# A change to a kernel

A Trainium2 kernel in raw Bass. Each change is traced through the code before it is run; then its result is given, and at the end why.

## The inputs

From the reference program:

~~~python
kernel_name = 'mk_conv_preact_d2_conv_nchw256_r2_909901'
_drawn_inputs = setup_inputs
def setup_inputs(seed: int=0):
    np.random.seed(seed)
    _w = jnp.asarray
    def _rec_inputs():
        import jax
        import jax.numpy as jnp
        _gk = jax.random.key(seed)
        x = -0.000125 + 0.9999 * jax.random.normal(jax.random.fold_in(_gk, 1), (2, 128, 128, 128), jnp.float32)
        return x
    x = _rec_inputs()
    def _L0_conv_setup():
        import jax, jax.numpy as jnp
        import numpy as np
        DIM = 128
        NUM_HEADS = 16
        WS = 8
        key = jax.random.key(seed)
        ks = jax.random.split(key, 6)
        B, C, H, W = (2, DIM, 128, 128)
        std = 1.0 / np.sqrt(C)
        x = jax.random.normal(ks[0], (B, C, H, W), dtype=jnp.float32)
        ac_w = jax.random.normal(ks[1], (C,), dtype=jnp.float32) * std
        ac_b = jax.random.normal(ks[2], (C,), dtype=jnp.float32) * 0.01
        qkv_w = jax.random.normal(ks[3], (3 * C, C), dtype=jnp.float32) * std
        proj_w = jax.random.normal(ks[4], (C, C), dtype=jnp.float32) * std
        proj_b = jax.random.normal(ks[5], (C,), dtype=jnp.float32) * 0.01
        return {'x': x, 'ac_w': ac_w, 'ac_b': ac_b, 'qkv_w': qkv_w, 'proj_w': proj_w, 'proj_b': proj_b}
    _L0_conv_all = _L0_conv_setup()
    _L0_conv_in = {k: v for k, v in _L0_conv_all.items() if k in ('ac_w', 'ac_b', 'qkv_w', 'proj_w', 'proj_b')}
    del _L0_conv_all
    def _L1_conv_setup():
        import jax, jax.numpy as jnp
        import numpy as np
        key = jax.random.key(seed)
        k1, k2, k3 = jax.random.split(key, 3)
        B, C, H, Wd = (16, 128, 56, 56)
        inp = jax.random.normal(k1, (B, C, H, Wd), dtype=jnp.float32)
        W = jax.random.normal(k2, (C, C, 3, 3), dtype=jnp.float32) / np.sqrt(C * 9)
        bias = jax.random.uniform(k3, (C, 1, 1), dtype=jnp.float32)
        return {'inp': inp, 'W': W, 'bias': bias}
    _L1_conv_all = _L1_conv_setup()
    _L1_conv_in = {k: v for k, v in _L1_conv_all.items() if k in ('W', 'bias')}
    del _L1_conv_all
    return {'x': x, 'L0_conv_ac_w': _L0_conv_in['ac_w'], 'L0_conv_ac_b': _L0_conv_in['ac_b'], 'L0_conv_qkv_w': _L0_conv_in['qkv_w'], 'L0_conv_proj_w': _L0_conv_in['proj_w'], 'L0_conv_proj_b': _L0_conv_in['proj_b'], 'L1_conv_W': _L1_conv_in['W'], 'L1_conv_bias': _L1_conv_in['bias']}
def setup_inputs(seed=0):
    import zlib
    import numpy as np
    out = dict(_drawn_inputs(seed))
    spreads = {}
    factors = {'L0_conv_ac_b': 40.345, 'L0_conv_proj_b': 5.661}
    for name, (base, spread) in spreads.items():
        noise = np.random.default_rng([zlib.crc32(name.encode()), seed]).standard_normal(out[name].shape)
        drawn = base * np.exp(spread * noise) if base else spread * noise
        out[name] = jnp.asarray(drawn.astype(out[name].dtype))
    for name, factor in factors.items():
        out[name] = (out[name] * factor).astype(out[name].dtype)
    return out
~~~

## The kernel

This version passes the check below. Parts that the changes do not touch are left out, as marked.

~~~python
from contextlib import ExitStack
import concourse.bass as bass
from concourse import mybir
F32 = mybir.dt.float32
F16 = mybir.dt.float16
ALU = mybir.AluOpType
ACT = mybir.ActivationFunctionType
AX = mybir.AxisListType
P = 128
BATCH = 2
C = 128
SIDE = 128
PIX = SIDE * SIDE
HEADS, HD, WS = 16, 8, 8
WIN = WS * WS
GROUPS, GC = 32, 4
EPS = 1e-5
UW = 8
UT = UW * WIN
UCOL = UW * WS
ACROSS = SIDE // UCOL
UNITS = PIX // UT
HG, HJ = 4, 4
PAIRS = UW // 2
PARTS = 3
ROWS = HJ * HD * PARTS
MROWS = 2 * HJ
HP = HEADS // 2
VC = 4 * HD
BUFS = 3
G_MAX = 6.0
PAIR_MAX = 4096.0
# ... lines 33 to 35 left out
CROWS = 8
CUNITS = SIDE // CROWS
HALO = CROWS + 2
WIDE = SIDE + 2
TAPS = 9
CHUNK = 4
AHEAD = 4
# ... lines 43 to 48 stand in the diff
            return ctx.enter_context(nc.sbuf_tensor(name, shape, dt))
        img = sb("img", [P, SIDE, SIDE])
        q_stack = sb("q_stack", [P, BUFS, HG, UT], F16)
        k_stack = sb("k_stack", [P, BUFS, HG, HJ, UT], F16)
        v_ext = sb("v_ext", [P, BUFS, UW, HP, VC])
# ... lines 54 to 60 left out
        ident = sb("ident", [P, P])
        share = sb("share", [P, P])
        ones = sb("ones", [2, P])
        vecs = sb("vecs", [P, 4])
        st = sb("st", [P, UNITS, 6])
        sc = sb("sc", [P, 24])
        cf = sb("cf", [P, 12])
# ... lines 68 to 76 stand in the diff
        probs = part(1024, 2 * 512).rearrange("p (s t) -> p s t", s=2)
# ... lines 78 to 88 stand in the diff
        c_out = [part(4096 + i * 1024, 1024).rearrange("p (r c) -> p r c", r=CROWS) for i in range(2)]
        raw_qkv = part(0, 384).rearrange("p (t c) -> p t c", t=3)
        raw_proj = part(384, 256).rearrange("p (a c r) -> p a c r", a=2, c=4)
        raw_conv = part(640, C * TAPS).rearrange("p (i k) -> p i k", k=TAPS)
        ps = ctx.enter_context(nc.psum_tensor("ps", [P, 8, 512], F32))
        S_B, ST_B, PV_B, GA, GB = 0, 2, 4, 6, 7
        m4 = sb("m4", [P, HJ])
        names = {}
        def sem(name, per=1):
            s = ctx.enter_context(nc.semaphore(name))
            names[name] = (s, per)
            return s
        aff_done = sem("aff_done"); gpre_done = sem("gpre_done"); g32_done = sem("g32_done")
        g_hi_done = sem("g_hi_done", 2); g_lo_done = sem("g_lo_done", 2)
        q_done = sem("q_done"); k_done = sem("k_done"); v_done = sem("v_done", 2)
# ... lines 104 to 150 stand in the diff
            with eng.Fori(0, (CUNITS - 4) // 2) as t:
                one(t * 2 + 1, 1, False, False)
                one(t * 2 + 2, 0, False, False)
            for t in range(CUNITS - 3, CUNITS):
                one(t, t % 2, False, t == CUNITS - 1)
        def key_major(row, by_window=False):
            if by_window:
                return row.rearrange("p (w k) -> p k w", w=UW)
            return row.rearrange("p (k w) -> p k w", w=UW)
        def peeled(i, k):
            return isinstance(i, int) and i == k
        def before_last(t):
            return 1 if peeled(t, CUNITS - 2) else 0
        def v_heads(bank, parity):
# ... lines 165 to 171 stand in the diff
            sp.dma_start(raw_qkv, qkv_w.rearrange("(t d) c -> d t c", t=3)).then_inc(w_in, 16)
            for a in range(2):
                sp.dma_start(raw_proj[:, a, :, 0:2 * HD], proj_w[:, a * 64:(a + 1) * 64].rearrange("o (c r) -> o c r", r=16)).then_inc(w_in, 16)
            sp.dma_start(raw_conv, conv_w.rearrange("o i h w -> o i (h w)")).then_inc(w_in, 16)
            for i, v in enumerate((ac_w, ac_b, proj_b)):
                sp.dma_start(vecs[:, i:i + 1], v.rearrange("(c a) -> c a", a=1)).then_inc(w_in, 16)
# ... lines 178 to 183 stand in the diff
                    if "B" in on:
                        d, mb = n + 2, (m + 2) % BUFS
                        after(sp, stack_in, d - 1)
                        for s in (q_lo_done, q_hi_done, k_hi_done, k_lo_done):
                            after(sp, s, d)
                        both = stackd[mb].rearrange("a r s t -> r a s t")
                        sp.dma_start(both[:, :, 0:2, :], qk[:, :, :].rearrange("p (a s) t -> p a s t", s=2)).then_inc(qk_sent, 16)
                        sp.dma_start(both[:, :, 2, :], qk[:, 1:3, :]).then_inc(qk_sent, 16)
                        after(sp, qk_sent, d)
# ... lines 193 to 198 stand in the diff
                            sp.dma_start(k_stack[n_r * j:n_r * j + n_r, mb, :, j, :], k_rows[j]).then_inc(stack_in, 16)
                    if "C" in on:
                        d, mb = n + 1, (m + 1) % BUFS
                        after(sp, m_in, d - 1)
                        after(sp, m_hi_done, d)
                        after(sp, m_lo_done, d)
                        sp.dma_start(maxd[mb], m_pair[:, :, :]).then_inc(m_sent, 16)
                        after(sp, m_sent, d)
                        after(sp, st_done, d - BUFS)
                        sp.dma_start(q_stack[ROWS:ROWS + MROWS, mb, :, :].rearrange("r g (p t) -> r (g p) t", p=PAIRS),
                                     maxd[mb].rearrange("(a j) s t -> (j s) a t", j=HJ)).then_inc(m_in, 16)
                iterations(sp, b, one)
                def conv_one(t, par, top, bottom):
                    n = t + b * CUNITS
                    row = t * CROWS
# ... lines 214 to 229 left out
        def _(pool):
# ... lines 231 to 243 left out
            g.affine_select(out=ident[:, :], in_=ident[:, :], compare_op=ALU.not_equal, fill=1.0,
                            base=0, pattern=[[-1, P]], channel_multiplier=1).then_inc(pool_set, 1)
            pool.wait_ge(pool_set, 7)
            sv = share[:, :].rearrange("p (a c) -> p a c", c=GC)
            g.affine_select(out=sv, in_=sv, compare_op=ALU.is_ge, fill=0.0,
                            base=0, pattern=[[-GC, GROUPS], [0, GC]], channel_multiplier=1).then_inc(pool_set, 1)
            pool.wait_ge(pool_set, 8)
            mv = m4[ROWS:P, :]
            g.affine_select(out=mv, in_=mv, compare_op=ALU.is_ge, fill=0.0,
                            base=0, pattern=[[-2, HJ]], channel_multiplier=1).then_inc(pool_set, 1)
            pool.wait_ge(pool_set, 9)
            g.affine_select(out=sv, in_=sv, compare_op=ALU.is_ge, fill=0.0,
                            base=GC - 1, pattern=[[GC, GROUPS], [0, GC]], channel_multiplier=-1).then_inc(pool_set, 1)
            pool.wait_ge(pool_set, 10)
            g.affine_select(out=mv, in_=mv, compare_op=ALU.is_ge, fill=0.0,
                            base=1, pattern=[[2, HJ]], channel_multiplier=-1).then_inc(pool_set, 1)
            pool.wait_ge(pool_set, 11)
            g.memset(k_stack[:, :, :, :, :].bitcast(F32), 0.0).then_inc(pool_set, 1)
# ... lines 262 to 287 stand in the diff
                    after(pool, cev_done, n)
                    g.tensor_tensor(c_out[par][:, :, :], c_out[par][:, :, :],
                                    img[:, bass.ds(t * CROWS, CROWS), :], ALU.add).then_inc(cadd_done, 1)
                conv_units(pool, b, conv_one)
        @block.scalar
        def _(act):
            a = nc.scalar
            for n in COUNTED:
                s, per = names[n]
                act.sem_inc(s, AHEAD * per)
# ... lines 298 to 300 left out
            act.wait_ge(pe_step, 3)
            a.copy(w_hi[:, :, :], ps[:, 0, 0:3 * P].rearrange("p (t d) -> p t d", t=3)).then_inc(act_step, 1)
            act.wait_ge(pe_step, 4)
            a.copy(pw[:, :, :], ps[:, 1, 0:2 * P].rearrange("p (t d) -> p t d", t=2)).then_inc(act_step, 1)
            for j in range(3):
                k0, k1 = 4 * j, min(4 * j + 4, TAPS)
                act.wait_ge(pe_step, 5 + j)
# ... lines 308 to 313 stand in the diff
                        after(act, st_done, n, w + 1)
# ... lines 315 to 347 stand in the diff
                            act.wait_ge(coef_ready, 2 * b + 1)
# ... lines 349 to 369 stand in the diff
                    n = t + b * CUNITS
                    def high(t, n, par, r0, r1):
                        after(act, conv_done, n - 2)
                        a.activation(cx_hi[par][:, r0:r1, 1:1 + SIDE], img[:, bass.ds(t * CROWS - 1 + r0, r1 - r0), :],
                                     ACT.Identity, scale=cf[:, C_SLOPE:C_SLOPE + 1], bias=cf[:, C_OFF:C_OFF + 1]).then_inc(chi_done, 1)
                    if top:
                        act.wait_ge(coef_ready, 2 * b + 2)
# ... lines 377 to 379 left out
                    for c in range(2):
                        after(act, conv_done, n, c + 1)
                        after(act, out_done, n - 2)
                        a.activation(c_out[par][:, CHUNK * c:CHUNK * c + CHUNK, :],
                                     ps[:, 2 * par + c, :].rearrange("p (r c) -> p r c", r=CHUNK), ACT.Identity,
                                     scale=ws[:, R_CONV:R_CONV + 1], bias=vecs[:, 3:4]).then_inc(cev_done, 1)
                conv_units(act, b, conv_one)
        @block.vector
        def _(dve):
            v = nc.vector
            chain = [0]
            def link(ins):
                chain[0] += 1
                ins.then_inc(dve_step, 1)
                dve.wait_ge(dve_step, chain[0])
            dve.wait_ge(w_in, 16 * 8)
            v.tensor_reduce(am[:, 0:1], raw_qkv, AX.XY, ALU.max, apply_absolute_value=True).then_inc(amax_done, 1)
            v.tensor_reduce(am[:, 1:2], raw_conv, AX.XY, ALU.max, apply_absolute_value=True).then_inc(amax_done, 1)
            dve.wait_ge(pe_step, 1)
            link(v.tensor_reduce(am[0:2, 2:3], ps[0:2, 0, 0:P], AX.X, ALU.max))
            dve.wait_ge(pool_set, 7)
            v.tensor_scalar(am[0:2, 4:6], ident[0:2, 0:2], am[0:2, 2:3], None, ALU.mult).then_inc(diag_done, 1)
            dve.wait_ge(pe_step, 2)
            link(v.tensor_scalar(am[:, 6:8], ps[:, 0, 0:2], TINY, None, ALU.max))
            link(v.reciprocal(ws[:, 6:8], am[:, 6:8]))
            for col, src, f in ((S_QKV, ws[:, 6:7], QKV_SCALE), (S_CONV, ws[:, 7:8], CONV_SCALE),
                                (R_QKV, am[:, 6:7], 1.0 / QKV_SCALE), (R_CONV, am[:, 7:8], 1.0 / CONV_SCALE)):
# ... lines 407 to 412 stand in the diff
            for i in range(UNITS):
                dve.wait_ge(x_in[i // 8], 16)
                last = v.bn_stats(st[:, i, :], flat[:, i * UT:(i + 1) * UT])
            link(last)
            def norm(k):
# ... lines 418 to 420 left out
                v.bn_aggr(sc[:, 0:2], st[:, :, :].rearrange("p u s -> p (u s)")).then_inc(aggr_done, 1)
# ... lines 422 to 425 left out
                v.tensor_tensor(dev, t1, var, ALU.add).then_inc(dev_done, 1)
                dve.wait_ge(gvar_done, k + 1)
                v.tensor_scalar(gv, ps[:, GA, 1:2], EPS, None, ALU.add).then_inc(var_done, 1)
# ... lines 429 to 436 left out
            for c in range(3):
                if c == 0:
                    dve.wait_ge(act_step, 1)
                    link(v.tensor_tensor(w_lo[:, :, :], ps[:, 0, 0:3 * P].rearrange("p (t d) -> p t d", t=3), w_hi[:, :, :], ALU.subtract))
                k0, k1 = 4 * c, min(4 * c + 4, TAPS)
# ... lines 442 to 448 stand in the diff
            for b in range(BATCH):
                gm, r, t0, t1 = norm(2 * b)
                link(v.tensor_tensor(t0, r, vecs[:, 0:1], ALU.mult))
                link(v.tensor_tensor(t1, t0, gm, ALU.mult))
                link(v.tensor_tensor(sc[:, 9:10], vecs[:, 1:2], t1, ALU.subtract))
                link(v.tensor_tensor(cf[:, A_SLOPE:A_SLOPE + 1], t0, r, ALU.mult))
                link(v.tensor_tensor(cf[:, A_OFF:A_OFF + 1], sc[:, 9:10], r, ALU.mult))
                v.tensor_copy(cf[:, A_MEAN:A_MEAN + 1], gm).then_inc(coef_ready, 1)
# ... lines 457 to 474 stand in the diff
                            if p == 0 and h == 0:
                                after(dve, mt_done, n)
                            v.tensor_reduce(m_all[:, 0, 2 * h:2 * h + 2, p, :],
                                            ps[:, S_B + h, :].rearrange("p (g j k) -> p g j k", g=2, k=WIN), AX.X,
                                            ALU.max).then_inc(max_done, 1)
# ... lines 480 to 500 stand in the diff
                        after(dve, g32_done, n + 2)
                        v.scalar_tensor_tensor(out=gpre.rearrange("p (r c) -> p r c", r=WS),
                                               in0=img[:, bass.ds(row, WS), bass.ds(col, UCOL)],
# ... lines 504 to 524 stand in the diff
                gm, r, t0, t1 = norm(2 * b + 1)
                link(v.tensor_copy(cf[:, C_SLOPE:C_SLOPE + 1], r))
                link(v.tensor_tensor(t0, gm, r, ALU.mult))
                v.tensor_scalar(cf[:, C_OFF:C_OFF + 1], t0, -1.0, None, ALU.mult).then_inc(coef_ready, 1)
                dve.wait_ge(coef_ready, 2 * b + 2)
                for buf in cx_hi + cx_lo:
                    v.memset(buf[:, :, 0:WIDE:WIDE - 1], 0.0).then_inc(pads_zero, 1)
                for buf in (cx_hi[0], cx_lo[0]):
                    v.memset(buf[:, 0, 1:1 + SIDE], 0.0).then_inc(pads_zero, 1)
                def conv_one(t, par, top, bottom):
                    n = t + b * CUNITS
                    def low(t, n, par, r0, r1):
                        rows = cx32[:, r0:r1, :]
                        after(dve, clo_done, n - 1)
                        v.tensor_scalar(rows, img[:, bass.ds(t * CROWS - 1 + r0, r1 - r0), :],
                                        cf[:, C_SLOPE:C_SLOPE + 1], cf[:, C_OFF:C_OFF + 1], ALU.mult, ALU.add).then_inc(cx_done, 1)
# ... lines 541 to 566 left out
        def _(pe):
            t_ = nc.tensor
# ... lines 569 to 594 left out
            for b in range(BATCH):
                norm(2 * b)
                def one(i, m, on):
                    n = i + b * UNITS
                    def project(which, bank, event):
                        mb = (m + 2) % BUFS
                        three(ps[:, bank, :], w_hi[:, which, :], w_lo[:, which, :],
                              g_hi[:, mb, :, 0, :], g_lo[:, mb, :, 0, :]).then_inc(event, 1)
                    def v_rows(h):
                        mb = (m + 2) % BUFS
                        bank = GA + h
                        if h == 0:
                            after(pe, q_lo_done, n + 2)
                        else:
                            after(pe, k_lo_done, n + 2)
                        for w in range(4 * h, 4 * h + 4):
                            twice = [g[:, mb, w, :, :].rearrange("p e q -> p (e q)") for g in (g_hi, g_lo)]
# ... lines 612 to 619 stand in the diff
                            after(pe, max_done, n + 1, 2 * p + h - 1)
                            for gg in range(2):
                                for w in range(2):
# ... lines 623 to 630 stand in the diff
                        after(pe, exp_done, n, w - 1)
# ... lines 632 to 639 stand in the diff
                        if w % 4 == 0:
                            after(pe, o_done, n - 1, w // 4 + 1)
                        for hp in range(HP):
                            a, c = hp // 4, hp % 4
                            col = (w % 4) * P + a * WIN
                            mm = t_.matmul(ps[32 * c:32 * c + 32, PV_B + w // 4, col:col + WIN],
                                           v_ext[:, m, w, hp, :], probs[:, w % 2, hp * WIN:(hp + 1) * WIN],
                                           start=True, stop=True)
                        mm.then_inc(pv_done, 1)
                    def output(d):
                        after(pe, o_done, d)
                        for a in range(2):
                            mm = t_.matmul(ps[:, GB, :], pw[:, a, :], o_n[:, :, a, :], start=(a == 0), stop=(a == 1))
                        mm.then_inc(proj_done, 1)
                    if "B" in on:
                        after(pe, g_hi_done, n + 2)
                        after(pe, g_lo_done, n + 2)
                        after(pe, m_lo_done, n)
# ... lines 658 to 690 stand in the diff
                    n = t + b * CUNITS
                    after(pe, chi_done, n)
                    after(pe, clo_done, n)
                    if top:
                        pe.wait_ge(pads_zero, 8 * b + 6)
                    if bottom:
                        pe.wait_ge(pads_zero, 8 * b + 8)
                    for c in range(2):
                        after(pe, cev_done, n - 2, c + 1)
                        for k in range(TAPS):
                            rows = slice(CHUNK * c + k // 3, CHUNK * c + k // 3 + CHUNK)
                            cols = slice(k % 3, k % 3 + SIDE)
                            mm = three(ps[:, 2 * par + c, :], c_hi[:, k, :], c_lo[:, k, :],
                                       cx_hi[par][:, rows, cols], cx_lo[par][:, rows, cols],
                                       first=(k == 0), last=(k == TAPS - 1))
# ... lines 706 to 726 left out
~~~

## The check

Each version is built for the chip and then run in the instruction-level simulator with its race detector on. The run must end, and the outputs must be finite and agree with the reference within bounds. A version can fail by a data race, a semaphore race, a deadlock, NaN or inf, wrong values, a read of memory that it has not written, or a refusal by the build. The simulator fills memory that was never written with NaN and refuses most reads of bytes that still belong to an earlier tile.

## Change 1, to the kernel above

~~~diff
--- before.py
+++ after.py
@@ -43,6 +43,7 @@
 def build(nc, x, ac_w, ac_b, qkv_w, proj_w, proj_b, conv_w, conv_b, out):
     stackd = nc.dram_tensor("stack_scratch", [BUFS, 2, P, PARTS, UT], F16, kind="Internal").ap()
     maxd = nc.dram_tensor("max_scratch", [BUFS, PAIRS * HEADS, 2, P], F16, kind="Internal").ap()
+    zerod = nc.dram_tensor("zero_scratch", [MROWS, HG, UT], F16, kind="Internal").ap()
     ctx = ExitStack()
     with ctx:
         def sb(name, shape, dt=F32):
@@ -68,9 +69,8 @@
         am = sb("am", [P, 8])
         ws = sb("ws", [P, 8])
         m_all = sb("m_all", [P, 2, HG, PAIRS, HJ])
-        tick = sb("tick", [P, 1])
         m_pair = sb("m_pair", [PAIRS * HEADS, 2, P], F16)
-        work = sb("work", [P, 6912])
+        work = sb("work", [P, 6656])
         def part(at, n):
             return work[:, at:at + n]
         qk = part(0, 1024).bitcast(F16).rearrange("p (s t) -> p s t", s=4)
@@ -78,11 +78,11 @@
         aff = part(2048, 512)
         gpre = part(2560, 512)
         g32 = part(3072, 512)
-        rden = part(3584, 512)
-        rsh = part(4096, 512)
+        sums = part(3584, 512)
+        guess = part(4096, 512)
+        recip = part(6144, 512)
         o_n = part(4608, 1024).rearrange("p (w a q) -> p w a q", w=UW, a=2)
         res = part(5632, 512)
-        n16 = HALO * WIDE
         cx_hi = [part(i * 652, 650).bitcast(F16).rearrange("p (r c) -> p r c", r=HALO) for i in range(2)]
         cx_lo = [part(1304 + i * 652, 650).bitcast(F16).rearrange("p (r c) -> p r c", r=HALO) for i in range(2)]
         cx32 = part(2608, HALO * SIDE).rearrange("p (r c) -> p r c", r=HALO)
@@ -104,47 +104,50 @@
         q_hi_done = sem("q_hi_done"); q_lo_done = sem("q_lo_done")
         k_hi_done = sem("k_hi_done"); k_lo_done = sem("k_lo_done")
         v_even_done = sem("v_even_done", 2); v_odd_done = sem("v_odd_done", 2)
-        qk_sent = sem("qk_sent", 32); stack_in = sem("stack_in", 80)
+        qk_sent = sem("qk_sent", 32); stack_in = sem("stack_in", 96)
         s_done = sem("s_done", 8); max_done = sem("max_done", 8)
         mt_done = sem("mt_done"); m_hi_done = sem("m_hi_done"); m_lo_done = sem("m_lo_done")
         m_sent = sem("m_sent", 16); m_in = sem("m_in", 16)
         st_done = sem("st_done", 8); exp_done = sem("exp_done", 8); pv_done = sem("pv_done", 8)
-        rden_done = sem("rden_done", 2); rsh_done = sem("rsh_done", 2); o_done = sem("o_done", 2)
+        sums_done = sem("sums_done", 2); ln_done = sem("ln_done", 2); guess_done = sem("guess_done", 2)
+        near_done = sem("near_done", 2); recip_done = sem("recip_done", 2); o_done = sem("o_done", 2)
         proj_done = sem("proj_done"); res_done = sem("res_done"); x1_done = sem("x1_done")
         bn_done = sem("bn_done")
         chi_done = sem("chi_done"); cx_done = sem("cx_done"); clo_done = sem("clo_done")
         conv_done = sem("conv_done", 2); cev_done = sem("cev_done", 2); cadd_done = sem("cadd_done")
         out_done = sem("out_done", 16); next_in = sem("next_in", 16); nbn_done = sem("nbn_done")
         settled = sem("settled")
-        w_in = sem("w_in"); x_in = [sem(f"x_in{i}") for i in range(4)]
+        zeros_out = sem("zeros_out"); w_in = sem("w_in"); x_in = [sem(f"x_in{i}") for i in range(4)]
         pool_set = sem("pool_set"); pe_step = sem("pe_step"); act_step = sem("act_step")
         dve_step = sem("dve_step"); coef_ready = sem("coef_ready"); pads_zero = sem("pads_zero")
         aggr_done = sem("aggr_done"); gmean_done = sem("gmean_done"); dev_done = sem("dev_done")
         gvar_done = sem("gvar_done"); var_done = sem("var_done"); root_done = sem("root_done")
         amax_done = sem("amax_done"); diag_done = sem("diag_done"); scaled_done = sem("scaled_done")
         COUNTED = [n for n in names if n not in (
-            "settled w_in x_in0 x_in1 x_in2 x_in3 pool_set pe_step act_step dve_step coef_ready pads_zero "
+            "settled zeros_out w_in x_in0 x_in1 x_in2 x_in3 pool_set pe_step act_step dve_step coef_ready pads_zero "
             "amax_done diag_done scaled_done aggr_done gmean_done dev_done gvar_done var_done root_done".split())]
         def after(eng, s, unit, k=None):
             name = next(n for n, (h, _) in names.items() if h is s)
             per = names[name][1]
             eng.wait_ge(s, unit * per + (AHEAD * per + (per if k is None else k)))
             if eng is nc.sync:
-                eng.sem_inc(settled, 1)
+                settle(eng)
+        def settle(eng):
+            eng.sem_inc(settled, 1)
         def pixels(u):
             return (u // ACROSS) * WS, (u % ACROSS) * UCOL
         block = ctx.enter_context(nc.Block())
         def iterations(eng, b, one):
             def active(i):
-                return {s for s, lead in (("G", 3), ("B", 2), ("C", 1), ("D", 0), ("R", -1))
+                return {s for s, lead in (("G", 3), ("B", 2), ("C", 1), ("D", 0), ("R", -1), ("X", -2))
                         if 0 <= i + lead < UNITS}
-            first, turns = 1, (UNITS - 4) // BUFS
+            first, turns = 2, (UNITS - 5) // BUFS
             for i in range(-3, first):
                 one(i, i % BUFS, active(i))
             with eng.Fori(0, turns) as t:
                 for k in range(BUFS):
                     one(t * BUFS + (first + k), (first + k) % BUFS, active(first))
-            for i in range(first + turns * BUFS, UNITS + 1):
+            for i in range(first + turns * BUFS, UNITS + 2):
                 one(i, i % BUFS, active(i))
         def conv_units(eng, b, one):
             one(0, 0, True, False)
@@ -165,7 +168,7 @@
             rows = slice(64 * parity, 64 * parity + 64)
             return ps[rows, bank, :].rearrange("p (w h e d) -> p w h e d", w=4, e=2, d=HD)[:, :, :, parity, :]
         A_SLOPE, A_OFF, A_MEAN, C_SLOPE, C_OFF = 0, 1, 2, 3, 4
-        S_QKV, S_CONV, R_QKV, R_CONV, R_EXP = 0, 1, 2, 3, 4
+        S_QKV, S_CONV, R_QKV, R_CONV, R_EXP, R_RES = 0, 1, 2, 3, 4, 5
         @block.sync
         def _(sp):
             sp.wait_ge(pool_set, 1)
@@ -178,6 +181,9 @@
             sp.dma_start(vecs[:, 3:4], conv_b.rearrange("c a b -> c (a b)")).then_inc(w_in, 16)
             for i in range(4):
                 sp.dma_start(img[:, 32 * i:32 * i + 32, :], x[0, :, 32 * i:32 * i + 32, :]).then_inc(x_in[i], 16)
+            sp.wait_ge(pool_set, 12)
+            sp.dma_start(zerod, k_stack[0:MROWS, 0, :, 0, :]).then_inc(zeros_out, 16)
+            sp.wait_ge(zeros_out, 16)
             for b in range(BATCH):
                 def one(i, m, on):
                     n = i + b * UNITS
@@ -193,6 +199,7 @@
                         after(sp, st_done, d - BUFS)
                         sp.dma_start(q_stack[0:ROWS, mb, :, :],
                                      stackd[mb, 0].rearrange("(g r) s t -> (r s) g t", g=HG)).then_inc(stack_in, 16)
+                        sp.dma_start(q_stack[ROWS:ROWS + MROWS, mb, :, :], zerod).then_inc(stack_in, 16)
                         k_rows = stackd[mb, 1].rearrange("(g j d) s t -> j (d s) g t", g=HG, j=HJ)
                         for j in range(HJ):
                             n_r = HD * PARTS
@@ -262,26 +269,35 @@
             pool.wait_ge(pool_set, 12)
             g.memset(v_ext[:, :, :, :, :], 0.0).then_inc(pool_set, 1)
             pool.wait_ge(pool_set, 13)
+            g.memset(q_stack[ROWS:P, :, :, :], 0.0).then_inc(pool_set, 1)
+            pool.wait_ge(pool_set, 14)
             ve = v_ext[:, :, :, :, :].rearrange("p m w h v -> p (m w h) v")
             g.memset(ve[0:64, :, 2 * HD:3 * HD], 1.0).then_inc(pool_set, 1)
-            pool.wait_ge(pool_set, 14)
+            pool.wait_ge(pool_set, 15)
             g.memset(ve[64:P, :, 3 * HD:4 * HD], 1.0).then_inc(pool_set, 1)
-            pool.wait_ge(pool_set, 15)
+            pool.wait_ge(pool_set, 16)
             for b in range(BATCH):
                 def one(i, m, on):
                     n = i + b * UNITS
+                    def nearness(d, h):
+                        after(pool, guess_done, d, h + 1)
+                        after(pool, o_done, d, h)
+                        g.tensor_tensor(recip, sums, guess, ALU.mult).then_inc(near_done, 1)
+                    if "X" in on:
+                        row, col = pixels(i - 2)
+                        here = img[:, bass.ds(row, WS), bass.ds(col, UCOL)]
+                        after(pool, res_done, n - 2)
+                        g.tensor_tensor(here, here, res.rearrange("p (r c) -> p r c", r=WS), ALU.add).then_inc(x1_done, 1)
                     if "R" in on:
-                        d = n - 1
-                        row, col = pixels(i - 1)
-                        here = img[:, bass.ds(row, WS), bass.ds(col, UCOL)]
-                        after(pool, res_done, d)
-                        g.tensor_tensor(here, here, res.rearrange("p (r c) -> p r c", r=WS), ALU.add).then_inc(x1_done, 1)
+                        nearness(n - 1, 1)
                     if "G" in on:
                         d, mb = n + 3, m % BUFS
                         after(pool, g_hi_done, d)
                         for e in range(2):
                             g.tensor_tensor(g_lo[:, mb, :, e, :], g32.rearrange("p (w q) -> p w q", w=UW),
                                             g_hi[:, mb, :, e, :], ALU.subtract).then_inc(g_lo_done, 1)
+                    if "D" in on:
+                        nearness(n, 0)
                 iterations(pool, b, one)
                 def conv_one(t, par, top, bottom):
                     n = t + b * CUNITS
@@ -308,6 +324,7 @@
                 a.copy(c_hi[:, k0:k1, :], ps[:, 2 + j, 0:(k1 - k0) * P].rearrange("p (t d) -> p t d", t=k1 - k0)).then_inc(act_step, 1)
             for b in range(BATCH):
                 root(2 * b)
+                act.preload_act_table_set("natural_log_exp_and_others")
                 def one(i, m, on):
                     n = i + b * UNITS
                     def exps(w):
@@ -315,33 +332,17 @@
                         after(act, pv_done, n, w - 1)
                         a.activation(probs[:, w % 2, :], ps[:, ST_B + w % 2, :], ACT.Exp,
                                      scale=ws[:, R_EXP:R_EXP + 1]).then_inc(exp_done, 1)
-                    if "B" in on:
-                        after(act, q_done, n + 2)
-                        after(act, qk_sent, n + 1)
-                        a.copy(qk[:, 1, :], ps[:, GA, :]).then_inc(q_hi_done, 1)
-                        after(act, k_done, n + 2)
-                        a.copy(key_major(qk[:, 2, :]), key_major(ps[:, GB, :], True)).then_inc(k_hi_done, 1)
-                    if "D" in on:
-                        exps(0)
-                    for h in range(2):
-                        if "B" in on:
-                            mb = (m + 2) % BUFS
-                            after(act, v_done, n + 2, h + 1)
-                            after(act, pv_done, n + 2 - BUFS)
-                            a.copy(v_ext[0:64, mb, 4 * h:4 * h + 4, :, 0:HD],
-                                   v_heads(GA + h, 0)).then_inc(v_even_done, 1)
-                        if "D" in on:
-                            exps(1 + h)
-                    if "D" in on:
-                        exps(3)
-                    if "R" in on:
-                        after(act, proj_done, n - 1)
-                        after(act, x1_done, n - 2)
-                        a.activation(res.rearrange("p (y n x) -> p n y x", y=WS, n=UW),
-                                     ps[:, GB, :].rearrange("p (n y x) -> p n y x", y=WS, n=UW), ACT.Identity,
-                                     scale=ws[:, R_QKV:R_QKV + 1], bias=vecs[:, 2:3]).then_inc(res_done, 1)
-                    if "D" in on:
-                        exps(4)
+                    def guesses(d, h):
+                        after(act, sums_done, d, h + 1)
+                        a.activation(guess, sums, ACT.Ln).then_inc(ln_done, 1)
+                        after(act, ln_done, d, h + 1)
+                        a.activation(guess, guess, ACT.Exp, scale=-1.0).then_inc(guess_done, 1)
+                    def v_even(h):
+                        mb = (m + 2) % BUFS
+                        after(act, v_done, n + 2, h + 1)
+                        after(act, pv_done, n + 2 - BUFS)
+                        a.copy(v_ext[0:64, mb, 4 * h:4 * h + 4, :, 0:HD],
+                               v_heads(GA + h, 0)).then_inc(v_even_done, 1)
                     if "G" in on:
                         row, col = pixels(i + 3)
                         if peeled(i, -3):
@@ -349,21 +350,47 @@
                         after(act, gpre_done, n + 2)
                         a.activation(aff.rearrange("p (r c) -> p r c", r=WS), img[:, bass.ds(row, WS), bass.ds(col, UCOL)],
                                      ACT.Identity, scale=cf[:, A_SLOPE:A_SLOPE + 1], bias=cf[:, A_OFF:A_OFF + 1]).then_inc(aff_done, 1)
-                    if "D" in on:
-                        exps(5)
-                    if "C" in on:
-                        after(act, mt_done, n + 1)
-                        after(act, m_sent, n)
-                        a.mul(m_pair[:, 0, :], ps[0:PAIRS * HEADS, GA, 0:P], 1.0 / PAIR_MAX).then_inc(m_hi_done, 1)
-                    if "D" in on:
-                        exps(6)
+                    if "B" in on:
+                        after(act, q_done, n + 2)
+                        after(act, qk_sent, n + 1)
+                        a.copy(qk[:, 1, :], ps[:, GA, :]).then_inc(q_hi_done, 1)
+                        after(act, k_done, n + 2)
+                        a.copy(key_major(qk[:, 2, :]), key_major(ps[:, GB, :], True)).then_inc(k_hi_done, 1)
+                    if "R" in on:
+                        guesses(n - 1, 1)
+                    if "D" in on:
+                        exps(0)
+                    if "B" in on:
+                        v_even(0)
+                    if "D" in on:
+                        exps(1)
                     if "G" in on:
                         after(act, g32_done, n + 3)
                         after(act, v_done, n)
                         for e in range(2):
                             a.copy(g_hi[:, m % BUFS, :, e, :], g32.rearrange("p (w q) -> p w q", w=UW)).then_inc(g_hi_done, 1)
                     if "D" in on:
+                        exps(2)
+                    if "B" in on:
+                        v_even(1)
+                    if "D" in on:
+                        for w in (3, 4, 5):
+                            exps(w)
+                    if "C" in on:
+                        after(act, mt_done, n + 1)
+                        after(act, m_sent, n)
+                        a.mul(m_pair[:, 0, :], ps[0:PAIRS * HEADS, GA, 0:P], 1.0 / PAIR_MAX).then_inc(m_hi_done, 1)
+                    if "D" in on:
+                        exps(6)
+                    if "R" in on:
+                        after(act, proj_done, n - 1)
+                        after(act, x1_done, n - 2)
+                        a.activation(res.rearrange("p (y n x) -> p n y x", y=WS, n=UW),
+                                     ps[:, GB, :].rearrange("p (n y x) -> p n y x", y=WS, n=UW), ACT.Identity,
+                                     scale=ws[:, R_RES:R_RES + 1], bias=vecs[:, 2:3]).then_inc(res_done, 1)
+                    if "D" in on:
                         exps(7)
+                        guesses(n, 0)
                 iterations(act, b, one)
                 root(2 * b + 1)
                 def conv_one(t, par, top, bottom):
@@ -407,6 +434,7 @@
                 link(v.tensor_scalar(ws[:, col:col + 1], src, f, None, ALU.mult))
             link(v.tensor_scalar(ws[:, 5:6], ws[:, R_QKV:R_QKV + 1], HD ** -0.5, None, ALU.mult))
             link(v.tensor_tensor(ws[:, R_EXP:R_EXP + 1], ws[:, 5:6], ws[:, R_QKV:R_QKV + 1], ALU.mult))
+            link(v.tensor_scalar(ws[:, R_RES:R_RES + 1], ws[:, R_QKV:R_QKV + 1], -1.0, None, ALU.mult))
             v.tensor_scalar(raw_qkv, raw_qkv, ws[:, S_QKV:S_QKV + 1], None, ALU.mult).then_inc(scaled_done, 1)
             v.tensor_scalar(raw_conv, raw_conv, ws[:, S_CONV:S_CONV + 1], None, ALU.mult).then_inc(scaled_done, 1)
             flat = img[:, :, :].rearrange("p r c -> p (r c)")
@@ -442,7 +470,7 @@
                 dve.wait_ge(act_step, 3 + c)
                 link(v.tensor_tensor(c_lo[:, k0:k1, :], ps[:, 2 + c, 0:(k1 - k0) * P].rearrange("p (t d) -> p t d", t=k1 - k0),
                                      c_hi[:, k0:k1, :], ALU.subtract))
-            dve.wait_ge(pool_set, 15)
+            dve.wait_ge(pool_set, 16)
             for j in range(HJ):
                 rows = k_stack[ROWS:ROWS + MROWS, :, :, j, :].rearrange("p m g t -> p (m g) t")
                 link(v.tensor_scalar(rows, rows, m4[ROWS:ROWS + MROWS, j:j + 1], None, ALU.add))
@@ -457,18 +485,25 @@
                 dve.wait_ge(coef_ready, 2 * b + 1)
                 def one(i, m, on):
                     n = i + b * UNITS
+                    def sum_rows(d, h):
+                        after(dve, pv_done, d, 4 * h + 4)
+                        after(dve, recip_done, d, h)
+                        settle(dve)
+                        v.stream_shuffle(sums, ps[:, PV_B + h, :], [16 + j % 16 for j in range(32)]).then_inc(sums_done, 1)
                     def divide(d, h):
-                        after(dve, pv_done, d, 4 * h + 4)
-                        after(dve, o_done, d, h)
-                        v.reciprocal(rden, ps[:, PV_B + h, :]).then_inc(rden_done, 1)
-                        after(dve, rden_done, d, h + 1)
-                        v.memset(tick[:, :], 0.0)
-                        v.stream_shuffle(rsh, rden, [16 + j % 16 for j in range(32)]).then_inc(rsh_done, 1)
-                        after(dve, rsh_done, d, h + 1)
+                        after(dve, near_done, d, h + 1)
+                        v.scalar_tensor_tensor(out=recip, in0=recip, scalar=-2.0, in1=guess,
+                                               op0=ALU.add, op1=ALU.mult).then_inc(recip_done, 1)
+                        after(dve, recip_done, d, h + 1)
                         after(dve, proj_done, d - 1)
                         v.tensor_tensor(o_n[:, 4 * h:4 * h + 4, :, :],
                                         ps[:, PV_B + h, :].rearrange("p (w a q) -> p w a q", w=4, a=2),
-                                        rsh.rearrange("p (w a q) -> p w a q", w=4, a=2), ALU.mult).then_inc(o_done, 1)
+                                        recip.rearrange("p (w a q) -> p w a q", w=4, a=2), ALU.mult).then_inc(o_done, 1)
+                    def v_odd(h):
+                        after(dve, v_done, n + 2, h + 1)
+                        after(dve, pv_done, n + 2 - BUFS)
+                        v.tensor_copy(v_ext[64:P, (m + 2) % BUFS, 4 * h:4 * h + 4, :, HD:2 * HD],
+                                      v_heads(GA + h, 1)).then_inc(v_odd_done, 1)
                     def row_max(p):
                         for h in range(2):
                             after(dve, s_done, n + 1, 2 * p + h + 1)
@@ -480,21 +515,8 @@
                     if peeled(i, 0) and b:
                         after(dve, out_done, b * CUNITS - 1)
                     if "R" in on:
-                        divide(n - 1, 1)
-                    if "B" in on:
-                        after(dve, q_hi_done, n + 2)
-                        v.tensor_tensor(qk[:, 0, :], ps[:, GA, :], qk[:, 1, :], ALU.subtract).then_inc(q_lo_done, 1)
-                        after(dve, k_hi_done, n + 2)
-                        v.tensor_tensor(key_major(qk[:, 3, :]), key_major(ps[:, GB, :], True), key_major(qk[:, 2, :]),
-                                        ALU.subtract).then_inc(k_lo_done, 1)
-                    for p in range(PAIRS):
-                        if "C" in on:
-                            row_max(p)
-                        if "B" in on and p < 2:
-                            after(dve, v_done, n + 2, p + 1)
-                            after(dve, pv_done, n + 2 - BUFS)
-                            v.tensor_copy(v_ext[64:P, (m + 2) % BUFS, 4 * p:4 * p + 4, :, HD:2 * HD],
-                                          v_heads(GA + p, 1)).then_inc(v_odd_done, 1)
+                        divide(n - 1, 0)
+                        sum_rows(n - 1, 1)
                     if "G" in on:
                         row, col = pixels(i + 3)
                         after(dve, aff_done, n + 3)
@@ -504,21 +526,42 @@
                                                scalar=cf[:, A_MEAN:A_MEAN + 1],
                                                in1=aff.rearrange("p (r c) -> p r c", r=WS),
                                                op0=ALU.subtract, op1=ALU.mult).then_inc(gpre_done, 1)
+                    if "B" in on:
+                        after(dve, q_hi_done, n + 2)
+                        v.tensor_tensor(qk[:, 0, :], ps[:, GA, :], qk[:, 1, :], ALU.subtract).then_inc(q_lo_done, 1)
+                        after(dve, k_hi_done, n + 2)
+                        v.tensor_tensor(key_major(qk[:, 3, :]), key_major(ps[:, GB, :], True), key_major(qk[:, 2, :]),
+                                        ALU.subtract).then_inc(k_lo_done, 1)
+                    if "G" in on:
                         after(dve, gpre_done, n + 3)
                         after(dve, g_lo_done, n + 2)
                         v.tensor_scalar(g32.rearrange("p (n y x) -> p y n x", n=UW, y=WS),
                                         gpre.rearrange("p (y n x) -> p y n x", y=WS, n=UW),
                                         0.0, G_MAX, ALU.max, ALU.min).then_inc(g32_done, 1)
-                    if "D" in on:
-                        divide(n, 0)
+                    if "C" in on:
+                        row_max(0)
+                    if "B" in on:
+                        v_odd(0)
+                    if "C" in on:
+                        row_max(1)
+                    if "R" in on:
+                        divide(n - 1, 1)
+                    if "C" in on:
+                        row_max(2)
+                    if "B" in on:
+                        v_odd(1)
+                    if "C" in on:
+                        row_max(3)
+                    if "D" in on:
+                        sum_rows(n, 0)
                     if "C" in on:
                         after(dve, m_hi_done, n + 1)
                         v.scalar_tensor_tensor(out=m_pair[:, 1, :], in0=ps[0:PAIRS * HEADS, GA, 0:P], scalar=1.0 / PAIR_MAX,
                                                in1=m_pair[:, 0, :], op0=ALU.mult, op1=ALU.subtract).then_inc(m_lo_done, 1)
-                    if "R" in on:
-                        row, col = pixels(i - 1)
-                        after(dve, x1_done, n - 1)
-                        v.bn_stats(st[:, bass.ds(i - 1, 1), :].rearrange("p a s -> p (a s)"),
+                    if "X" in on:
+                        row, col = pixels(i - 2)
+                        after(dve, x1_done, n - 2)
+                        v.bn_stats(st[:, bass.ds(i - 2, 1), :].rearrange("p a s -> p (a s)"),
                                    img[:, bass.ds(row, WS), bass.ds(col, UCOL)]).then_inc(bn_done, 1)
                 iterations(dve, b, one)
                 after(dve, bn_done, (b + 1) * UNITS - 1)
@@ -612,8 +655,8 @@
                             o = ps[:, bank, (w % 4) * P:(w % 4 + 1) * P]
                             mm = three(o, twice[0], twice[1], w_hi[:, 2, :], w_lo[:, 2, :])
                         mm.then_inc(v_done, 1)
-                    def keys(buf, rows, g, j0, j1, w):
-                        return k_stack[rows, buf, g, j0:j1, :].rearrange("p j (k n) -> p (j k) n", n=UW)[:, :, w]
+                    def keys(buf, g, j0, j1, w):
+                        return k_stack[:, buf, g, j0:j1, :].rearrange("p j (k n) -> p (j k) n", n=UW)[:, :, w]
                     def scores(p):
                         mb = (m + 1) % BUFS
                         for h in range(2):
@@ -623,8 +666,8 @@
                                     win = 2 * p + w
                                     tok = slice(win * WIN, (win + 1) * WIN)
                                     mm = t_.matmul(ps[64 * w:64 * w + 64, S_B + h, gg * 256:gg * 256 + 256],
-                                                   q_stack[0:ROWS, mb, 2 * h + gg, tok],
-                                                   keys(mb, slice(0, ROWS), 2 * h + gg, 0, HJ, win), start=True, stop=True)
+                                                   q_stack[:, mb, 2 * h + gg, tok],
+                                                   keys(mb, 2 * h + gg, 0, HJ, win), start=True, stop=True)
                             mm.then_inc(s_done, 1)
                     def scores_t(w):
                         tok = slice(w * WIN, (w + 1) * WIN)
@@ -632,8 +675,8 @@
                         for hp in range(HP):
                             g, j = hp // 2, 2 * (hp % 2)
                             mm = t_.matmul(ps[:, ST_B + w % 2, hp * WIN:(hp + 1) * WIN],
-                                           keys(m, slice(0, ROWS + MROWS), g, j, j + 2, w),
-                                           q_stack[0:ROWS + MROWS, m, g, tok], start=True, stop=True)
+                                           keys(m, g, j, j + 2, w),
+                                           q_stack[:, m, g, tok], start=True, stop=True)
                         mm.then_inc(st_done, 1)
                     def weigh(w):
                         after(pe, exp_done, n, w + 1)
@@ -658,33 +701,50 @@
                         project(0, GA, q_done)
                         after(pe, res_done, n - 2)
                         project(1, GB, k_done)
-                    for w in range(UW):
-                        if "C" in on and w < PAIRS:
-                            if w == 0:
-                                after(pe, stack_in, n + 1)
-                            scores(w)
-                        if "D" in on:
-                            if w == 0:
-                                after(pe, m_in, n)
+                    if "C" in on:
+                        after(pe, stack_in, n + 1)
+                        scores(0)
+                    if "D" in on:
+                        after(pe, m_in, n)
+                        scores_t(0)
+                    if "C" in on:
+                        scores(1)
+                    if "D" in on:
+                        scores_t(1)
+                    if "B" in on:
+                        v_rows(0)
+                    if "D" in on:
+                        weigh(0)
+                    if "C" in on:
+                        scores(2)
+                    if "D" in on:
+                        scores_t(2)
+                        weigh(1)
+                    if "B" in on:
+                        v_rows(1)
+                    if "C" in on:
+                        scores(3)
+                    if "D" in on:
+                        for w in (3, 4, 5):
                             scores_t(w)
-                            if w > 0:
-                                weigh(w - 1)
-                        if "B" in on and w < 2:
-                            v_rows(w)
-                        if "R" in on and w == 2:
-                            if "B" in on:
-                                after(pe, v_even_done, n + 2)
-                                after(pe, v_odd_done, n + 2)
-                            output(n - 1)
-                        if "C" in on and w == 4:
-                            after(pe, max_done, n + 1)
-                            if "B" in on:
-                                after(pe, v_even_done, n + 2, 1)
-                                after(pe, v_odd_done, n + 2, 1)
-                            t_.transpose(ps[:, GA, 0:P], m_all[:, :, :, :, :].rearrange("p e g a j -> p (e g a j)"),
-                                         ident[:, :]).then_inc(mt_done, 1)
-                    if "D" in on:
-                        weigh(UW - 1)
+                            weigh(w - 1)
+                    if "R" in on:
+                        if "B" in on:
+                            after(pe, v_even_done, n + 2)
+                            after(pe, v_odd_done, n + 2)
+                        output(n - 1)
+                    if "C" in on:
+                        after(pe, max_done, n + 1)
+                        if "B" in on:
+                            after(pe, v_even_done, n + 2, 1)
+                            after(pe, v_odd_done, n + 2, 1)
+                        t_.transpose(ps[:, GA, 0:P], m_all[:, :, :, :, :].rearrange("p e g a j -> p (e g a j)"),
+                                     ident[:, :]).then_inc(mt_done, 1)
+                    if "D" in on:
+                        for w in (6, 7):
+                            scores_t(w)
+                            weigh(w - 1)
+                        weigh(7)
                 iterations(pe, b, one)
                 norm(2 * b + 1)
                 def conv_one(t, par, top, bottom):
~~~

### Trace

1. Hunks in order.
   - Adds `zerod`; drops `tick`; `work` 6912→6656; `rden`/`rsh` become `sums`, `guess`, `recip`; `n16` goes.
   - Semaphores: `stack_in` per 96; new `sums_done`, `ln_done`, `guess_done`, `near_done`, `recip_done`, `zeros_out`; `settle`.
   - `iterations`: stage "X" at lead -2, `first` 2, tail to `UNITS + 2`.
   - Sync: zero DMA out of `k_stack`, and a zero DMA into `q_stack[96:104]` per unit.
   - Pool: memset of `q_stack[ROWS:P]`, `pool_set` to 16, `nearness`, x1 moved to X.
   - ScalarE: table preload, `guesses`, reordered stages, `R_RES`.
   - VectorE: `R_RES`, wait 16, `sum_rows`/`divide` split, reordering, `bn_stats` in X.
   - PE: `keys`/`scores`/`scores_t` over 128 partitions, window loop unrolled in a new order.

2. Layout of `work`. `sums` is 3584–4096, `guess` 4096–4608, `o_n` 4608–5632, `res` 5632–6144, `recip` 6144–6656. These do not overlap, and the end equals the size. `c_out` ends at 4096+2048=6144. Shrinking loses no printed user. A use of `tick` or `n16` in left-out lines cannot be seen.

3. Loop bounds. UNITS is 32. Peeled i=-3..1; turns=(32-5)//3=9 covers i=2..28; the tail is 29..33. `active(2)` contains G,B,C,D,R,X. At i=28, G needs i+3=31<32, and X needs i-2>=0 at i=2. i=33 holds only X, unit 31. Slots `(first+k)%3` match i%3 throughout. The later wait for `bn_done` at unit 31 is met at i=33.

4. Are the extra contraction rows written and harmless? `k_stack` is wholly memset (`pool_set` 12); VectorE adds `m4` on rows 96–103 after `pool_set` 16. `q_stack[96:128]` is memset at 14. Rows 104–127 are zero on both sides. For `scores`, the k rows 96–103 carry the mask, so the q rows must be zero. The slot held the old maxima of unit d-3. The DMA `q_stack[ROWS:ROWS + MROWS, mb, :, :], zerod` comes after `st_done` d-3 and adds 16: six DMAs, 96 in all, which is the new per. PE waits for the full `stack_in` of n+1 before `scores(0)`, so it meets zeros. The maxima DMA for d is issued after `m_hi_done` and `m_lo_done` of d, which follow the transpose, `max_done`, `s_done` and so all scores of d. `scores_t` waits for `m_in`. Both orders close.

5. Source of `zerod`: `k_stack[0:8, 0, :, 0, :]` has shape [8,4,512], equal to the tensor. Sync waits for `pool_set` 12, whose increment is that memset's own (the wait before it is 11). `zeros_out` 16 is awaited before any `stack_in` DMA overwrites rows 0–7 or reads `zerod`. It is excluded from COUNTED, so its wait is not met early.

6. `pool_set` chain: `v_ext` 13, `q_stack` 14, ones 15, ones 16. VectorE waits for 16. Sync's writes into `q_stack` follow `q_lo_done`, from VectorE past that wait.

7. Is the arithmetic right? guess=exp(-ln s); recip=s·guess; then (recip-2)·guess is minus the Newton-refined 1/s. `o_n` is negated. `res` uses `R_RES` = -`R_QKV`, restoring the sign before the bias. `R_RES` is column 5, whose temporary use ends in the `R_EXP` line, linked before. An exp error of about 165 ULP is squared away. The shuffle maps partitions 0–7 to 16–23 and 8–15 to 24–31, where the ones columns of `v_ext` put the even and odd sums; all lanes therefore hold positive sums and Ln sees no V values. Ln and Exp share `natural_log_exp_and_others`, as the Trainium skill's page "ScalarE: Activation LUTs" says.

8. Engine legality. `recip`, `sums`, `guess` are SBUF, so Pool may multiply them. The shuffle reads one PSUM operand; the "VectorE: DVE Perf Modes" page of the Trainium skill lists it with a PSUM rate. The last multiply has one PSUM input. The memset starts at partition 96. `preload_act_table_set` is a builder call that no printed line confirms.

9. Single buffers. `sum_rows(d,h)` waits `recip_done` with k=h: target 2d+8+h, all earlier halves. The previous `recip_done` follows the previous `near_done`, so the readers of `sums` are finished. ScalarE overwrites `guess` after `sums_done`, which follows the previous `recip_done`, the last reader of `guess`. Between Ln and Exp it waits for `ln_done`. Pool overwrites `recip` after `o_done(d, h)`, the previous reader. VectorE waits its own `recip_done` before the multiply. `settle(dve)` raises a semaphore nobody waits on, so it creates no ambiguous wait.

10. Is a PV bank reused early? `weigh(0)` of n waits `o_done(n-1,1)`, `weigh(4)` waits 2. Both the shuffle and the multiply precede `o_done`. `sum_rows(n,0)` reads bank 4 while PE writes bank 5: different banks.

11. Deadlock, middle trip n. VectorE starts with `divide(n-1,0)`, needing Pool `nearness` at the end of n-1, needing `guesses` at the end of n-1, needing `sum_rows(n-1,0)`, needing `weigh(3)`: all in trip n-1. `sum_rows(n-1,1)` needs `weigh(7)` of n-1. ScalarE reaches `guesses(n-1,1)` after q/k copies, which need only `project`, and that needs `g_lo` n+2 from trip n-1. Pool then runs near(n-1,1), whose `o_done` 1 came from VectorE's first item. VectorE's `divide(n-1,1)` needs just that plus `row_max(0..1)`, whose scores PE issued before `weigh(0)`. `weigh(4)`, before `output(n-1)`, is thus fed.

12. Remainder of that trip. ScalarE `g_hi` precedes `exps(2)` and needs g32, ahead of `row_max` on VectorE. `v_even(1)` needs `v_rows(1)`, issued after `weigh(1)`, which needs `exps(1)`. `m_hi` after `exps(5)` needs the transpose; PE issues `scores_t(5)` and `weigh(3)` before it, so `exps(5)` is free. `exps(6)` needs `scores_t(6)` after the transpose, `res` needs output, `exps(7)` needs `weigh(5)`. `guesses(n,0)` needs `sum_rows(n,0)` after `row_max(3)`. No cycle appears.

13. Tail without B: does `output(29)` at i=30 overwrite bank 7 before `res(28)` is read? `weigh(4)` waited for exps of unit 30, later than `res(28)` in ScalarE's FIFO. At i=32, `weigh(7)` of 31 waited for `exps(7)`, issued after `res(30)`. For `res` itself, `res(n-1)` waits `x1_done` n-2, and Pool does that in the same trip first. The transpose at i=30 follows `scores_t(0)`'s `m_in`, hence `m_lo_done`.

14. Batch 1: `guess` lies over `c_out[0]`. Its first write waits for `sums_done`, issued by VectorE after `out_done` at i=0. Closed. At conv start `c_out` writes follow `bn_done` and the norm, so `res`, `o_n` and `guess` are spent.

15. Weighing: the riskiest new access is the read of `q_stack` rows 96–103 in `scores`, closed by the zero DMA within `stack_in` 96. The `guess` chain closes through `recip_done`. What remains is unseen use of removed names and the preload call. The forecast is a pass.

Verdict before the run: it passes the check (chance of passing: 81 in 100).

### Result

The version failed with a data race.

~~~text
PsumBankConflict: PSUM bank conflict (core 0): PE WRITE(ps) and the earlier DVE READ(ps) both use PSUM bank 6, partitions 64-95, and nothing orders them: the earlier instruction is DVE instruction #80 and engine PE is only synchronized with DVE instructions through #79.
Prior Instruction I-3304 : DVE TensorCopy wait:S[pv_done]>=16 out=[dt.float32@v_ext_set+393224:[[6144, 64], [32, 32], [1, 8]]] in=[dt.float32@ps_set+265224:[[4096, 64], [16, 32], [1, 8]]]  update:S[v_odd_done]++1
Current Instruction I-5125 :  PE Matmult wait:S[m_lo_done]>=4 out=[dt.float32@ps_set+3072:[[4096, 128], [1, 512]]] in=[dt.float16@g_hi_set+1024:[[3072, 128], [128, 8], [1, 64]], dt.float16@w_hi_set:[[384, 128], [1, 128]]] start_tensor_calc=True stop_tensor_calc=False tile_size=(128, 128) tile_position=(0, 0) 
~~~

## Trying a fix

PE's `project(0, GA, q_done)` writes bank 6 while `v_odd(0)` may still read it. `m_lo_done` at least 4 puts PE in trip -1; `pv_done` at least 16 puts the copy in trip -2. Trip -2 has B but neither C nor R, so its `v_odd_done` waits are absent and `m_lo_done` is met by the credit. Formerly `g32_done` and `g_hi_done` followed the V copies; the reordering put them before `v_odd` and `v_even(1)`, so `g_lo_done` orders nothing. Bank 7 has the same gap for `project(1, GB, k_done)` in trips -1, 0 and 1, since trips -2 to 0 lack R. PE needs both V copies of unit n+1 before either projection; one pair of waits there covers both banks in every trip and leaves the new order alone.

~~~diff
--- before.py
+++ after.py
@@ -699,4 +699,6 @@
                         after(pe, g_lo_done, n + 2)
                         after(pe, m_lo_done, n)
+                        after(pe, v_even_done, n + 1)
+                        after(pe, v_odd_done, n + 1)
                         project(0, GA, q_done)
                         after(pe, res_done, n - 2)
~~~

Each wait takes the full count of two for unit n+1, copied in the trip before. At i=-2 the target is 8, which the credit of four units meets; in batch 1 unit 31 is finished. Those copies depend on nothing PE issues later, so no cycle arises, and the next increments need a later `v_done`. The remaining risk is a second fault hidden so far, such as the PSUM shuffle or the new `guess` chain; both look ordered. Chance of passing: 83 in 100.

The patched version passed the check.

The run confirms that the two waits close the reported race and that no second fault stops the check; the patched version was not run on a chip. The patch cures the fault. That `g_lo_done` "orders nothing" goes too far: through `g_hi_done` it still follows `v_even(0)`, but neither `v_odd` copy nor `v_even(1)`. The cause overstates bank 7: "in trips -1, 0 and 1" should be trip -1, since at 0 and 1 `m_lo_done` follows VectorE's `v_odd(1)` and, through `m_hi_done`, ScalarE's `v_even(1)`. At trip -1 the Q projection now also waits for the bank 7 copies, giving up that overlap.

## Why change 1 failed

Two engines may not touch one PSUM bank in the same quadrant at once, so each reuse of a bank needs a wait that implies its last read. At trip -1, before the change, that order came only through the engines' program order behind the `g_hi_done` and `g_lo_done` waits. On a chip the fault can do harm: the Trainium skill's "PSUM — Partial Sum Buffer" page says colliding accesses raise an error and colliding readers mostly get wrong data. Q could also replace V before it is copied.

The trace in hindsight. No step visited the reuse of `GA` and `GB` from `v_rows` in one trip to `project` in the next. Steps 11 and 12 ran only a middle trip for the order of events, and only to look for a cycle. There the transpose waits for the V copies of `GA`, `output` waits for those of `GB`, and `m_lo_done` follows both, which hides the gap.

Step 3 listed the peeled trips but did not run their waits. Setting the new VectorE order, `g32_done` then `v_odd(0)`, beside PE's three waits at trip -1 would have shown that none implies the copy. Step 15 is therefore wrong to leave only the removed names and the preload call as open risks.

Step 11 also says the q/k copies "need only `project`, and that needs `g_lo` n+2". In fact `project` waits for `g_hi_done` and `m_lo_done` too, `project(1, GB, k_done)` follows a `res_done` wait, and the copies follow `qk_sent`. Step 11's claim that VectorE's `divide(n-1,1)` needs "just that plus `row_max(0..1)`" is also short: in program order it stands behind the `g32` line, the q and k subtractions and `v_odd(0)` too. Recounting the six `stack_in` DMAs of step 4 and the `recip_done` target 2d+8+h of step 9 confirms them.

To carry over. When a change reorders stages on an engine in a software pipeline, list for each reused PSUM bank which wait implied its last read, and test it in the prologue trips where some stages are absent and counted waits are met by initial credit.
